# A change to a kernel

A Trainium2 kernel in Tile for eight cores. Each change is traced through the code before it is run; then its result is given, and at the end why.

## The inputs

From the reference program:

~~~python
kernel_name = 'mk_flamingo_gated_d1_seqx_r8_33a254'
~~~

The reference program's inputs, by name, type and shape, before any split over the cores:

~~~text
x: bfloat16 [16, 128, 256]
ctx_2048: bfloat16 [16, 128, 256]
g_xattn: bfloat16 [1]
g_ffn: bfloat16 [1]
L0_xattn_ssm_kernel: bfloat16 [16, 256]
L0_xattn_D: bfloat16 [16]
L0_ffn_Wg: bfloat16 [256, 8]
L0_ffn_W1: bfloat16 [8, 256, 352]
L0_ffn_W3: bfloat16 [8, 256, 352]
L0_ffn_W2: bfloat16 [8, 352, 256]
L0_ffn_sw1: bfloat16 [256, 352]
L0_ffn_sw3: bfloat16 [256, 352]
L0_ffn_sw2: bfloat16 [352, 256]
~~~

## The kernel

This version passes the check below.

~~~python
import numpy as np
import ml_dtypes
from concourse import mybir, bass
G = [list(range(8))]
BF = mybir.dt.bfloat16
HF = mybir.dt.float16
F32 = mybir.dt.float32
F32R = mybir.dt.float32r
U16 = mybir.dt.uint16
U32 = mybir.dt.uint32
ALU = mybir.AluOpType
ACT = mybir.ActivationFunctionType
AX = mybir.AxisListType
ET = mybir.EngineType
EPS = 1e-5
EIGHT = ("core_a", "core_b", "hbm")
def input_shard_spec():
    return {
        "x": (None, EIGHT, None),
        "ctx_2048": (None, EIGHT, None),
        "L0_xattn_ssm_kernel": (EIGHT, None),
        "L0_xattn_D": (EIGHT,),
        "L0_ffn_W1": (EIGHT, None, None),
        "L0_ffn_W3": (EIGHT, None, None),
        "L0_ffn_W2": (EIGHT, None, None),
    }
def kernel(tc, ins, outs):
    nc = tc.nc
    out = outs[0]
    X, C = ins["x"], ins["ctx_2048"]
    V, A, P, T, S = nc.vector, nc.scalar, nc.gpsimd, nc.tensor, nc.sync
    p = np.arange(128)
    b_, j_ = p // 8, p % 8
    before = (b_[:, None] < b_[None, :]).astype(np.float32)
    same = (b_[:, None] == b_[None, :]).astype(np.float32)
    within = same * (j_[:, None] < j_[None, :])
    bfc = np.concatenate([before, same, within - same], 1)
    iok = np.broadcast_to(np.repeat(np.arange(1, 257), 16)[None, :], (128, 4096))
    slot_base = np.broadcast_to((256.0 * np.arange(8) + 1)[None, :, None], (128, 8, 2)).reshape(128, 16)
    reset = np.ones((128, 8, 16), np.float32)
    reset[:, :, 0] = 0
    iotap = 128.0 * np.arange(16)[None, :] + p[:, None] + 1.0
    f32c = np.concatenate([iotap, slot_base, reset.reshape(128, 128)], 1).astype(np.float32)
    c_bf = nc.inline_tensor(bfc.astype(ml_dtypes.bfloat16), name="c_bf")
    c_iok = nc.inline_tensor(iok[0:1].astype(np.float16), name="c_iok")
    c_f = nc.inline_tensor(f32c, name="c_f")
    with (
        tc.sbuf_pool(name="sb", bufs=1) as sb,
        tc.sbuf_pool(name="zp", bufs=4) as zp,
        tc.sbuf_pool(name="slp", bufs=8) as slp,
        tc.psum_pool(name="pst", bufs=2) as pst,
        tc.manual_schedule(engines={ET.PE, ET.DVE, ET.Activation, ET.Pool, ET.SP}),
    ):
        psy_cm = tc.psum_pool(name="psy", bufs=3)
        psy = psy_cm.__enter__()
        def tile(shape, dt, name):
            return sb.tile(shape, dt, name=name)
        kpad = tile([1, 384], BF, "kpad")
        cc_t = tile([128, 2, 256], BF, "cc_t")
        xx_t = tile([128, 2, 256], BF, "xx_t")
        D_bf = tile([128, 2], BF, "D_bf")
        g_bf = tile([128, 2], BF, "g_bf")
        toep = tile([128, 2, 256], BF, "toep")
        K = ins["L0_xattn_ssm_kernel"]
        onesf = tile([128, 128], F32, "onesf")
        warm = tile([128, 512], BF, "warm")
        V.memset(warm[:], 1.0)
        V.memset(kpad[:, 0:128], 0.0)
        k1 = K[1:2, :]
        S.dma_start(out=toep[:, 1, :], in_=bass.AP(k1.tensor, k1.offset - 127, [[1, 128], [1, 256]]))
        S.dma_start(out=xx_t[:, 1, :], in_=X[:, 8:16, :])
        S.dma_start(out=cc_t[:, 1, :], in_=C[:, 8:16, :])
        S.dma_start(out=kpad[:, 128:384], in_=K[0:1, :])
        S.dma_start(out=D_bf[:], in_=ins["L0_xattn_D"][:].unsqueeze(0).broadcast_to([128, 2]))
        S.dma_start(out=g_bf[:, 0:1], in_=ins["g_xattn"][:].unsqueeze(0).broadcast_to([128, 1]))
        S.dma_start(out=cc_t[:, 0, :], in_=C[:, 0:8, :])
        S.dma_start(out=xx_t[:, 0, :], in_=X[:, 0:8, :])
        pre = tile([1, 8], F32, "pre")
        V.memset(onesf[:], 1.0)
        A.activation(pre[:], onesf[0:1, 0:8], ACT.Exp)
        kb = kpad[:, 128:384]
        S.dma_start(out=toep[:, 0, :], in_=bass.AP(kb.tensor, kb.offset - 127, [list(kb.ap[0]), [1, 128], [1, 256]]))
        S.dma_start(out=g_bf[:, 1:2], in_=ins["g_ffn"][:].unsqueeze(0).broadcast_to([128, 1]))
        wg = tile([128, 2, 8], BF, "wg")
        S.dma_start(out=wg[:], in_=ins["L0_ffn_Wg"].rearrange("(c p) e -> p c e", p=128))
        cbf = tile([128, 384], BF, "cbf")
        S.dma_start(out=cbf[:], in_=c_bf[:, :])
        bef, sam, wms = cbf[:, 0:128], cbf[:, 128:256], cbf[:, 256:384]
        cf = tile([128, 160], F32, "cf")
        S.dma_start(out=cf[:], in_=c_f[:, :])
        iotap_t, slotb, rst = cf[:, 0:16], cf[:, 16:32].rearrange("p (e h) -> p e h", e=8), cf[:, 32:160]
        def wload(w1, w3, w2, nm):
            a = tile([128, 2, 352], BF, nm + "1")
            b = tile([128, 2, 352], BF, nm + "3")
            c = tile([128, 3, 256], BF, nm + "2")
            S.dma_start(out=a[:], in_=w1.rearrange("(c p) f -> p c f", p=128))
            S.dma_start(out=b[:], in_=w3.rearrange("(c p) f -> p c f", p=128))
            S.dma_start(out=c[:, 0:2, :], in_=w2[0:256, :].rearrange("(c p) f -> p c f", p=128))
            S.dma_start(out=c[0:96, 2, :], in_=w2[256:352, :])
            return a, b, c
        sw = wload(ins["L0_ffn_sw1"][:, :], ins["L0_ffn_sw3"][:, :], ins["L0_ffn_sw2"][:, :], "s")
        iok_t = tile([128, 256, 16], HF, "iok_t")
        S.dma_start(out=iok_t[:].rearrange("p s k -> p (s k)"), in_=c_iok[0:1, :].broadcast_to([128, 4096]))
        ew = wload(ins["L0_ffn_W1"][0], ins["L0_ffn_W3"][0], ins["L0_ffn_W2"][0], "e")
        xn = tile([128, 2, 256], BF, "xn")
        xn_all = tile([128, 8, 2, 256], BF, "xn_all")
        msk = tile([128, 2, 8], BF, "msk")
        msk_all = tile([128, 8, 2, 8], BF, "msk_all")
        oe = tile([128, 2, 256], BF, "oe")
        oe_all = [tile([128, 8, 128], BF, f"oe_all{i}") for i in range(4)]
        fin = [tile([128, n], BF, f"fin{i}") for i, n in enumerate((128, 128, 128, 128))]
        fin_all = [tile([128, 8, 256], BF, f"fin_all{h}") for h in range(2)]
        I_bf = tile([128, 128], BF, "I_bf")
        I_f = tile([128, 128], F32, "I_f")
        J_bf = tile([128, 128], BF, "J_bf")
        up = tile([128, 128], BF, "up")
        mhalf = tile([128, 2], F32, "mhalf")
        i8 = tile([128, 8], U32, "i8")
        ctr = tile([128, 2, 128], BF, "ctr")
        ones_h = tile([128, 128], HF, "ones_h")
        def select(t, pattern, base, mult, op, init, fill):
            V.memset(t[:], init)
            P.affine_select(out=t[:], in_=t[:], pattern=pattern, base=base, channel_multiplier=mult, compare_op=op, fill=fill)
        select(I_bf, [[-1, 128]], 0, 1, ALU.not_equal, 0.0, 1.0)
        select(up, [[1, 128]], -127, 1, ALU.is_ge, 1.0, 0.0)
        select(J_bf, [[1, 128]], -127, 1, ALU.not_equal, 0.0, 1.0)
        select(I_f, [[-1, 128]], 0, 1, ALU.not_equal, 0.0, 1.0)
        P.memset(mhalf[:], -0.5)
        P.iota(i8[:], pattern=[[1, 8]], base=0, channel_multiplier=0)
        P.memset(ctr[:], -1.0 / 256)
        P.affine_select(out=ctr[:, 0, :], in_=ctr[:, 0, :], pattern=[[-1, 128]], base=0, channel_multiplier=1,
                        compare_op=ALU.not_equal, fill=255.0 / 256)
        P.memset(ones_h[:], 1.0)
        pid = V.partition_id()
        dump = [None]
        def heat(n, cols=256):
            for _ in range(n):
                T.matmul(dump[0][:, 0:cols], warm[:, 0:128], warm[:, 0:cols], start=True, stop=True)
        def new_dump(pool, tag):
            dump[0] = pool.tile([128, 512], F32, name="dump", tag=tag)
        new_dump(psy, "y")
        H = (1, 0)
        cx = [tile([128, 2, 16, 12], BF, f"cx{h}") for h in range(2)]
        ch = [tile([128, 2, 16, 8], BF, f"ch{h}") for h in range(2)]
        cl = [tile([128, 2, 16, 8], BF, f"cl{h}") for h in range(2)]
        qx = [tile([128, 2, 16, 16], F32, f"qx{h}") for h in range(2)]
        def c_transposes(h):
            pt = pst.tile([128, 2, 128], BF, name="pt", tag="pt")
            for lc in range(2):
                T.transpose(pt[:, lc, :], cc_t[:, h, lc * 128:lc * 128 + 128], I_bf[:])
            s = pt[:].rearrange("p c (b j) -> p (c b) j", j=8)
            d = cx[h][:].rearrange("p c b k -> p (c b) k")
            A.copy(d[:, :, 4:12], s)
            A.copy(d[:, :, 0:4], s[:, :, 4:8])
        def c_split(h):
            c = cx[h][:].rearrange("p c b k -> p (c b) k")[:, :, 4:12]
            f = lambda t: t[:].rearrange("p c b j -> p (c b) j")
            V.tensor_scalar(out=f(ch[h]).bitcast(U16), in0=c.bitcast(U16), scalar1=0xFFF0, scalar2=None, op0=ALU.bitwise_and)
            V.tensor_tensor(out=f(cl[h]), in0=c, in1=f(ch[h]), op=ALU.subtract)
        kvt = [[[tile([128, 784], F32R, f"kv{h}{lc}{u}") for u in range(2)] for lc in range(2)] for h in range(2)]
        def kv(engs, h, lc, u):
            c = cx[h][:, lc]
            o = kvt[h][lc][u]
            c4 = c[:, :, 4:12]
            s = (ch if u == 0 else cl)[h][:, lc]
            def win(off, step, n):
                return bass.AP(c4.tensor, c4.offset + off, [list(c4.ap[0]), [step, n], [12, 16], [1, 8]])
            if engs[0]:
                engs[0].tensor_tensor(out=o[:, 0:256].rearrange("p (s b i) -> p s b i", s=2, b=16), in0=win(0, -4, 2),
                                      in1=s.unsqueeze(1).broadcast_to([128, 2, 16, 8]), op=ALU.mult)
            if engs[1]:
                engs[1].tensor_tensor(out=o[:, 256:784].rearrange("p (d b i) -> p d b i", d=3, b=16)[:, :, :, 0:8], in0=win(-1, -1, 3),
                                      in1=s.unsqueeze(1).broadcast_to([128, 3, 16, 8]), op=ALU.mult)
        def dup(h, lc, u):
            o = kvt[h][lc][u][:, 256:784].rearrange("p (g i) -> p g i", i=11)
            A.copy(o[:, :, 8:11], o[:, :, 0:3])
        tt = tile([128, 2, 256], F32R, "tt")
        tl = tile([128, 2, 128], F32R, "tl")
        tm = tile([128, 2, 128], BF, "tm")
        DI = tile([128, 2, 128], BF, "DI")
        tg = tile([128, 2], F32, "tg")
        qs = tile([128, 2, 6], F32, "qs")
        qmv = tile([128, 2, 2], F32, "qmv")
        qve = tile([128, 2], F32, "qve")
        qrs = tile([128, 2], F32, "qrs")
        qn = tile([128, 2, 256], F32, "qn")
        def toep_mask(h):
            V.tensor_tensor(out=tm[:, h, :], in0=toep[:, h, 0:128], in1=up[:], op=ALU.mult)
        def toep_mm(h, tp, part):
            if part == 0:
                T.matmul(tp[:, 128:256], J_bf[:], toep[:, h, 128:256], start=True, stop=True)
                T.matmul(tp[:, 0:128], J_bf[:], tm[:, h, :], start=True, stop=False)
            else:
                T.matmul(tp[:, 0:128], I_bf[:], DI[:, h, :], start=False, stop=True)
                A.copy(tt[:, h, :], tp[:])
        def toep_lo(h, tp):
            V.tensor_tensor(out=tl[:, h, :], in0=tp[:, 0:128], in1=tt[:, h, 0:128].bitcast(F32), op=ALU.subtract)
        def qstats(h):
            V.bn_aggr(qmv[:, h, :], qs[:, h, :])
            V.tensor_scalar(out=qve[:, h:h + 1], in0=qmv[:, h, 1:2], scalar1=EPS, scalar2=None, op0=ALU.add)
            P.tensor_tensor(out=qrs[:, h:h + 1], in0=qve[:, h:h + 1], in1=mhalf[:, 0:1], op=ALU.pow)
        def qnorm(h):
            V.tensor_scalar(out=qrs[:, h:h + 1], in0=qrs[:, h:h + 1], scalar1=tg[:, 0:1], scalar2=None, op0=ALU.mult)
            V.tensor_scalar(out=qn[:, h, :], in0=xx_t[:, h, :], scalar1=qmv[:, h, 0:1], scalar2=qrs[:, h:h + 1], op0=ALU.subtract, op1=ALU.mult)
        def q_transposes(h):
            pt = pst.tile([128, 2, 128], F32, name="ptq", tag="pt")
            for lc in range(2):
                T.transpose(pt[:, lc, :], qn[:, h, lc * 128:lc * 128 + 128], I_f[:])
            d = qx[h][:].rearrange("p c b k -> p (c b) k")
            s = pt[:].rearrange("p c (b j) -> p (c b) j", j=8)
            A.copy(d[:, :, 4:12], s)
            d0, s4 = d[:, :, 0:4], s[:, :, 4:8]
            A.copy(bass.AP(d0.tensor, d0.offset, [list(d0.ap[0]), [16, 32], [12, 2], [1, 4]]),
                   bass.AP(s4.tensor, s4.offset, [list(s4.ap[0]), [8, 32], [-4, 2], [1, 4]]))
        def conv_passes(h, lc):
            m, s, l = tt[:, h, 0:128], tt[:, h, 128:256], tl[:, h, :]
            if lc == 0:
                return [(m, kvt[h][0][0]), (l, kvt[h][0][0]), (m, kvt[h][0][1])]
            return [(s, kvt[h][0][0]), (s, kvt[h][0][1]), (m, kvt[h][1][0]), (l, kvt[h][1][0]), (m, kvt[h][1][1])]
        def conv_tile():
            return psy.tile([128, 4, 256], F32, name="y", tag="y")
        def conv_pass(y, w, k, first, last):
            T.matmul(y[:].rearrange("p s k -> p (s k)")[:, 0:432], w, k[:, 0:432], start=first, stop=last)
            T.matmul(y[:, 2:4, 0:176], w, k[:, 432:784].rearrange("p (d i) -> p d i", d=2), start=first, stop=last)
        def conv(h, lc):
            y = conv_tile()
            ps = conv_passes(h, lc)
            for n, (w, k) in enumerate(ps):
                conv_pass(y, w, k, n == 0, n == len(ps) - 1)
            return y
        def z_tile():
            return zp.tile([128, 9, 128], F32, name="z", tag="z")
        def z_mults(h, lc, z, y, *between):
            q = qx[h][:, lc]
            q0 = q[:, :, 4:12]
            def qv(off, step, n):
                return bass.AP(q0.tensor, q0.offset + off, [list(q0.ap[0]), [step, n], [16, 16], [1, 8]])
            zz = lambda a, b: z[:, a:b].rearrange("p s (b j) -> p s b j", j=8)
            V.tensor_tensor(out=zz(0, 2), in0=y[:, 0, :].rearrange("p (s b j) -> p s b j", s=2, b=16), in1=qv(0, -4, 2), op=ALU.mult)
            if between:
                between[0]()
            y1 = y[:, 1, 0:176]
            def yv(off, step):
                return bass.AP(y1.tensor, y1.offset + off, [list(y1.ap[0]), [step, 3], [11, 16], [1, 8]])
            V.tensor_tensor(out=zz(2, 5), in0=yv(0, 256), in1=qv(-1, -1, 3), op=ALU.mult)
            for f in between[1:]:
                f()
            V.tensor_tensor(out=zz(5, 8), in0=yv(1, 257), in1=qv(1, 1, 3), op=ALU.mult)
        def z_fold(z):
            P.tensor_tensor(out=z[:, 2:5], in0=z[:, 2:5], in1=z[:, 5:8], op=ALU.add)
        def z_sum(h, lc, z, o, n=8):
            T.matmul(o, I_bf[:], xx_t[:, h, lc * 128:lc * 128 + 128], start=True, stop=False)
            for i in range(n):
                T.matmul(o, z[:, i, :], I_f[:], is_transpose=True, start=False, stop=(i == n - 1))
        x1 = tile([128, 2, 256], F32, "x1")
        x1T = tile([128, 2, 128], F32, "x1T")
        xs = tile([128, 2, 2, 6], F32, "xs")
        mv = tile([128, 2, 2], F32, "mv")
        rs = tile([128, 2], F32, "rs")
        lg = tile([128, 2, 8], F32, "lg")
        lmax = tile([128, 2, 8], F32, "lmax")
        idx = tile([128, 2, 8], U32, "idx")
        nm = tile([128, 2], F32, "nm")
        ex = tile([128, 2, 8], F32, "ex")
        se = tile([128, 2], F32, "se")
        gate = tile([128, 2], F32, "gate")
        wgc = tile([128, 2, 8], F32, "wgc")
        def x_transposes(h, dst):
            pt = pst.tile([128, 2, 128], BF, name="ptx", tag="pt")
            for lc in range(2):
                T.transpose(pt[:, lc, :], xx_t[:, h, lc * 128:lc * 128 + 128], I_bf[:])
            for lc in range(2):
                A.copy(dst[lc], pt[:, lc, :])
        def centred_router(pw):
            for o in range(2):
                for i in range(2):
                    T.matmul(pw[:, o, :], ctr[:, 0 if i == o else 1, :], wg[:, i, :], start=(i == 0), stop=(i == 1))
        def logit_mm(h, lc, pl):
            T.matmul(pl[:], x1T[:, lc, :], wgc[:, lc, :], start=(lc == 0), stop=(lc == 1))
        def x1_transpose(h, lc):
            pt = pst.tile([128, 128], F32, name="ptx1", tag="pt")
            T.transpose(pt[:], x1[:, h, lc * 128:lc * 128 + 128], I_f[:])
            A.copy(x1T[:, lc, :], pt[:])
        def row_rs(h):
            P.tensor_tensor(out=rs[:, h:h + 1], in0=mv[:, h, 1:2], in1=mhalf[:, 0:1], op=ALU.pow)
        def add_eps(h):
            V.tensor_scalar(out=mv[:, h, 1:2], in0=mv[:, h, 1:2], scalar1=EPS, scalar2=None, op0=ALU.add)
        def gate_exp(h):
            A.activation(ex[:, h, :], lg[:, h, :], ACT.Exp, bias=nm[:, h:h + 1], scale=rs[:, h:h + 1], accum_out=se[:, h:h + 1])
        fin_outs = [fin_all[0][:], fin_all[1][:]]
        with tc.collective(replica_groups=G, shared_outs=[xn_all[:], msk_all[:], *[t[:] for t in oe_all]] + fin_outs, sems=9) as cc:
            def gather(dst, src, sem):
                cc.remote_dma_broadcast_einops(dst, src, remote_sem=cc.sems[sem], repeat="R p f -> S p R f")
            tp1 = pst.tile([128, 256], F32, name="tp", tag="pt")
            heat(9)
            toep_mask(1)
            V.bn_stats(qs[:, 1, :], xx_t[:, 1, :])
            qstats(1)
            toep_mm(1, tp1, 0)
            heat(2)
            c_transposes(1)
            c_split(1)
            P.tensor_tensor(out=DI[:], in0=I_bf[:].unsqueeze(1).broadcast_to([128, 2, 128]), in1=D_bf[:].unsqueeze(2).broadcast_to([128, 2, 128]), op=ALU.mult)
            A.activation(tg[:, 0:1], g_bf[:, 0:1], ACT.Tanh)
            kv((P, P), 1, 0, 1)
            heat(7)
            toep_mm(1, tp1, 1)
            kv((V, V), 1, 0, 0)
            qnorm(1)
            dup(1, 0, 0)
            heat(3)
            y10 = conv_tile()
            (p0, p1, p2) = conv_passes(1, 0)
            c_transposes(0)
            conv_pass(y10, *p0, True, False)
            dup(1, 0, 1)
            q_transposes(1)
            toep_lo(1, tp1)
            kv((V, V), 1, 1, 0)
            kv((P, P), 1, 1, 1)
            conv_pass(y10, *p1, False, False)
            conv_pass(y10, *p2, False, True)
            dup(1, 1, 0)
            c_split(0)
            toep_mask(0)
            tp0 = pst.tile([128, 256], F32, name="tp", tag="pt")
            y11 = conv_tile()
            ps11 = conv_passes(1, 1)
            conv_pass(y11, *ps11[0], True, False)
            conv_pass(y11, *ps11[1], False, False)
            toep_mm(0, tp0, 0)
            dup(1, 1, 1)
            toep_mm(0, tp0, 1)
            conv_pass(y11, *ps11[2], False, False)
            conv_pass(y11, *ps11[3], False, False)
            conv_pass(y11, *ps11[4], False, True)
            kv((P, P), 0, 0, 1)
            z10, z11, z00, z01 = (z_tile() for _ in range(4))
            def q0_stats():
                V.bn_stats(qs[:, 0, :], xx_t[:, 0, :])
            z_mults(1, 0, z10, y10, q0_stats, lambda: V.bn_aggr(qmv[:, 0, :], qs[:, 0, :]))
            V.tensor_scalar(out=qve[:, 0:1], in0=qmv[:, 0, 1:2], scalar1=EPS, scalar2=None, op0=ALU.add)
            kv((V, V), 0, 0, 0)
            P.tensor_tensor(out=qrs[:, 0:1], in0=qve[:, 0:1], in1=mhalf[:, 0:1], op=ALU.pow)
            dup(0, 0, 1)
            px10 = pst.tile([128, 144], F32, name="px10", tag="pt")
            z_sum(1, 0, z10, px10[:, 0:128])
            pw = px10[:, 128:144].rearrange("p (o e) -> p o e", o=2)
            centred_router(pw)
            dup(0, 0, 0)
            A.copy(x1[:, 1, 0:128], px10[:, 0:128])
            A.copy(wgc[:], pw)
            kv((P, P), 0, 1, 0)
            kv((None, P), 0, 1, 1)
            V.tensor_scalar(out=qrs[:, 0:1], in0=qrs[:, 0:1], scalar1=tg[:, 0:1], scalar2=None, op0=ALU.mult)
            V.tensor_scalar(out=qn[:, 0, :], in0=xx_t[:, 0, :], scalar1=qmv[:, 0, 0:1], scalar2=qrs[:, 0:1], op0=ALU.subtract, op1=ALU.mult)
            toep_lo(0, tp0)
            y00 = conv_tile()
            ps00 = conv_passes(0, 0)
            conv_pass(y00, *ps00[0], True, False)
            conv_pass(y00, *ps00[2], False, False)
            q_transposes(0)
            dup(0, 1, 0)
            conv_pass(y00, *ps00[1], False, True)
            x_transposes(0, [z00[:, 8, :], z01[:, 8, :]])
            z_mults(1, 1, z11, y11)
            kv((V, None), 0, 1, 1)
            y01 = conv_tile()
            ps01 = conv_passes(0, 1)
            conv_pass(y01, *ps01[0], True, False)
            conv_pass(y01, *ps01[1], False, False)
            A.activation(tg[:, 1:2], g_bf[:, 1:2], ACT.Tanh)
            conv_pass(y01, *ps01[2], False, False)
            conv_pass(y01, *ps01[3], False, False)
            dup(0, 1, 1)
            conv_pass(y01, *ps01[4], False, True)
            z_fold(z11)
            z_mults(0, 0, z00, y00)
            P.tensor_tensor(out=z00[:, 0:4], in0=z00[:, 0:4], in1=z00[:, 4:8], op=ALU.add)
            P.tensor_tensor(out=z00[:, 0:2], in0=z00[:, 0:2], in1=z00[:, 2:4], op=ALU.add)
            P.tensor_tensor(out=z00[:, 0], in0=z00[:, 0], in1=z00[:, 1], op=ALU.add)
            V.bn_stats(xs[:, 1, 0, :], x1[:, 1, 0:128])
            z_mults(0, 1, z01, y01)
            x1_transpose(1, 0)
            px11 = pst.tile([128, 128], F32, name="px11", tag="pt")
            z_sum(1, 1, z11, px11[:], 5)
            A.copy(x1[:, 1, 128:256], px11[:])
            V.bn_stats(xs[:, 1, 1, :], x1[:, 1, 128:256])
            zr = tile([128, 128], F32, "zr")
            V.tensor_reduce(out=zr[:], in_=z01[:, 2:9].rearrange("p s k -> p k s"), axis=AX.X, op=ALU.add)
            pl0 = psy.tile([128, 8], F32, name="pl0", tag="y")
            parts = [(z00[:, 8], 0), (z01[:, 0], 1), (z01[:, 1], 1), (z00[:, 0], 0), (zr[:], 1)]
            def logit_part(i):
                u, lc = parts[i]
                T.matmul(pl0[:], u, wgc[:, lc, :], start=(i == 0), stop=(i == 4))
            logit_part(0)
            logit_part(1)
            x1_transpose(1, 1)
            pl1 = pst.tile([128, 8], F32, name="pl", tag="pt")
            logit_part(2)
            logit_mm(1, 0, pl1)
            logit_mm(1, 1, pl1)
            logit_part(3)
            logit_part(4)
            pxy = [psy.tile([128, 128], F32, name=f"pxy{i}", tag="y") for i in range(2)]
            z_sum(0, 0, z00, pxy[0][:], 1)
            for i, u in enumerate((z01[:, 0], z01[:, 1], zr[:])):
                T.matmul(pxy[1][:], u, I_f[:], is_transpose=True, start=(i == 0), stop=(i == 2))
            V.max(lmax[:, 1, :], pl1[:])
            V.bn_aggr(mv[:, 1, :], xs[:, 1])
            V.max_index(idx[:, 1, :], lmax[:, 1, :], pl1[:])
            add_eps(1)
            V.tensor_tensor(out=msk[:, 1, :], in0=i8[:], in1=idx[:, 1, 0:1].broadcast_to([128, 8]), op=ALU.is_equal)
            V.max(lmax[:, 0, :], pl0[:])
            V.max_index(idx[:, 0, :], lmax[:, 0, :], pl0[:])
            V.tensor_tensor(out=msk[:, 0, :], in0=i8[:], in1=idx[:, 0, 0:1].broadcast_to([128, 8]), op=ALU.is_equal)
            row_rs(1)
            gather(msk_all[:].rearrange("p c h e -> p c (h e)"), msk[:].rearrange("p h e -> p (h e)"), 0)
            def x_norm(h):
                V.tensor_scalar(out=xn[:, h, :], in0=x1[:, h, :], scalar1=mv[:, h, 0:1], scalar2=rs[:, h:h + 1], op0=ALU.subtract, op1=ALU.mult)
            x_norm(1)
            for lc in range(2):
                V.bn_stats(xs[:, 0, lc, :], pxy[lc][:])
            A.copy(lg[:, 1, :], pl1[:])
            for lc in range(2):
                A.copy(x1[:, 0, lc * 128:lc * 128 + 128], pxy[lc][:])
            A.copy(lg[:, 0, :], pl0[:])
            V.bn_aggr(mv[:, 0, :], xs[:, 0])
            gather(xn_all[:, :, 1, :], xn[:, 1, :], 1)
            cc.wait_inc(cc.sems[0], 16, acquire=[msk_all[:]])
            mo = tile([128, 16], BF, "mo")
            sc16 = tile([128, 16], BF, "sc16")
            posm = tile([128, 16], HF, "posm")
            Pk = tile([128, 256, 16], BF, "Pk")
            mt = tile([128, 8, 16], BF, "mt")
            scan = tile([128, 8, 16], BF, "scan")
            V.tensor_copy(mo[:], msk_all[:].rearrange("p c h e -> p (c h) e")[:, :, bass.ds(pid, 1)].rearrange("p k o -> p (k o)"))
            add_eps(0)
            row_rs(0)
            nmr = tile([128, 1], F32, "nmr")
            P.tensor_scalar(out=nmr[:], in0=mv[:, 0, 0:1], scalar1=rs[:, 0:1], scalar2=-1.0, op0=ALU.mult, op1=ALU.mult)
            for h in H:
                P.tensor_scalar(out=nm[:, h:h + 1], in0=lmax[:, h, 0:1], scalar1=rs[:, h:h + 1], scalar2=-1.0, op0=ALU.mult, op1=ALU.mult)
            V.tensor_tensor_scan(out=sc16[:], data0=onesf[:, 0:16], data1=mo[:], initial=0.0, op0=ALU.mult, op1=ALU.add)
            xnT = tile([128, 2, 256], BF, "xnT")
            def own_transposes(h):
                pt = pst.tile([128, 2, 128], BF, name="ptn", tag="pt")
                for dc in range(2):
                    T.transpose(pt[:, dc, :], xn[:, h, dc * 128:dc * 128 + 128], I_bf[:])
                A.copy(xnT[:, :, h * 128:h * 128 + 128], pt[:])
            new_dump(pst, "pt")
            heat(11, 128)
            own_transposes(1)
            A.activation(xn[:, 0, :], x1[:, 0, :], ACT.Identity, bias=nmr[:], scale=rs[:, 0:1])
            gather(xn_all[:, :, 0, :], xn[:, 0, :], 2)
            cc.wait_inc(cc.sems[1], 16, acquire=[xn_all[:, :, 1, :]])
            cc.wait_inc(cc.sems[2], 16, acquire=[xn_all[:, :, 0, :]])
            heat(4, 128)
            pm16 = dump[0][:, 256:272]
            T.matmul(pm16, wms, mo[:], start=True, stop=False)
            T.matmul(pm16, bef, sc16[:, 15:16].broadcast_to([128, 16]), start=False, stop=False)
            T.matmul(pm16, sam, sc16[:], start=False, stop=True)
            def hidden_mm(w, rhs, f, n0, n, ph):
                m = 128 if f < 2 else 96
                for u in range(2):
                    for dc in range(2):
                        T.matmul(ph[0:m, u, :], w[u][:, dc, f * 128:f * 128 + m], rhs[:, dc, n0:n0 + n], start=(dc == 0), stop=(dc == 1))
            def hidden_act(f, n, ph):
                m = 128 if f < 2 else 96
                sl = slp.tile([128, 256], F32, name="sl", tag="sl")
                A.activation(sl[0:m, 0:n], ph[0:m, 0, :], ACT.Silu)
                return sl
            def hidden_mul(hT, f, n0, n, ph, sl):
                m = 128 if f < 2 else 96
                V.tensor_tensor(out=hT[0:m, f, n0:n0 + n], in0=ph[0:m, 1, :], in1=sl[0:m, 0:n], op=ALU.mult)
            def ffn_out(w, hT, po, t, a=0, b=256):
                for f in range(3):
                    m = 128 if f < 2 else 96
                    T.matmul(po[:], hT[0:m, f, t * 128:t * 128 + 128], w[2][0:m, f, a:b], start=(f == 0), stop=(f == 2))
            psy_cm.__exit__(None, None, None)
            psf_cm = tc.psum_pool(name="psf", bufs=6)
            psf = psf_cm.__enter__()
            shT = tile([128, 3, 256], BF, "shT")
            def shared_hidden(h, f0, nf):
                ph = psf.tile([128, nf, 2, 128], F32, name=f"ph{h}{f0}", tag="y")
                for f in range(nf):
                    hidden_mm(sw, xnT, f0 + f, h * 128, 128, ph[:, f])
                return ph
            def shared_act(h, f0, nf, ph):
                m = 128 if f0 < 2 else 96
                sl = slp.tile([128, 2, 128], F32, name="sl", tag="sl")
                A.activation(sl[0:m, 0:nf, :], ph[0:m, :, 0, :], ACT.Silu)
                return sl
            def shared_mul(h, f0, nf, ph, sl):
                m = 128 if f0 < 2 else 96
                V.tensor_tensor(out=shT[0:m, f0:f0 + nf, h * 128:h * 128 + 128], in0=ph[0:m, :, 1, :], in1=sl[0:m, 0:nf, :], op=ALU.mult)
            sh1 = [(1, f0, nf, shared_hidden(1, f0, nf)) for f0, nf in ((0, 2), (2, 1))]
            V.scalar_tensor_tensor(out=posm[:].rearrange("p (h c) -> p c h", h=2), in0=pm16.rearrange("p (c h) -> p c h", h=2), scalar=1.0,
                                   in1=mo[:].rearrange("p (c h) -> p c h", h=2), op0=ALU.add, op1=ALU.mult)
            def onehots(s, h):
                V.tensor_tensor(out=Pk[:, s * 128:s * 128 + 128, h * 8:h * 8 + 8], in0=posm[:, h * 8:h * 8 + 8].unsqueeze(1).broadcast_to([128, 128, 8]),
                                in1=iok_t[:, s * 128:s * 128 + 128, h * 8:h * 8 + 8], op=ALU.is_equal)
            onehots(0, 1)
            onehots(1, 1)
            V.tensor_copy(mt[:], msk_all[:].rearrange("p c h e -> p e (c h)"))
            onehots(0, 0)
            gate_exp(1)
            gate_exp(0)
            A.activation(pre[:], onesf[0:1, 0:8], ACT.Silu)
            V.tensor_tensor_scan(out=scan[:].rearrange("p e k -> p (e k)"), data0=rst, data1=mt[:].rearrange("p e k -> p (e k)"),
                                 initial=0.0, op0=ALU.mult, op1=ALU.add)
            onehots(1, 0)
            sl1 = [shared_act(*u) for u in sh1]
            shared_mul(*sh1[0], sl1[0])
            xdT = tile([128, 2, 256], BF, "xdT")
            ehT = tile([128, 3, 256], BF, "ehT")
            order = [(c, h) for h in H for c in range(8)]
            def dispatch(s, pd, ks):
                for n in ks:
                    c, h = order[n]
                    for dc in range(2):
                        T.matmul(pd[dc], xn_all[:, c, h, dc * 128:dc * 128 + 128], Pk[:, s * 128:s * 128 + 128, h * 8 + c], start=(n == 0), stop=(n == 15))
            def evac(s, pd):
                for dc in range(2):
                    A.copy(xdT[:, dc, s * 128:s * 128 + 128], pd[dc])
            pd = [[psf.tile([128, 128], F32, name=f"pd{s}{dc}", tag="y") for dc in range(2)] for s in range(2)]
            pd = [[t[:] for t in u] for u in pd]
            dispatch(0, pd[0], range(8))
            dispatch(1, pd[1], range(8))
            own_transposes(0)
            pp = pst.tile([128, 8, 16], F32, name="pp", tag="pt")
            T.matmul(pp[:], wms, mt[:], start=True, stop=False)
            T.matmul(pp[:], bef, scan[:, :, 15:16].broadcast_to([128, 8, 16]), start=False, stop=False)
            T.matmul(pp[:], sam, scan[:], start=False, stop=True)
            own_m = mt[:].rearrange("p e (c h) -> p e c h", h=2)[:, :, bass.ds(pid, 1), :]
            own_p = pp[:].rearrange("p e (c h) -> p e c h", h=2)[:, :, bass.ds(pid, 1), :]
            own = tile([128, 8, 2], F32, "own")
            keep = tile([128, 8, 2], F32, "keep")
            V.tensor_tensor(out=own[:], in0=own_p, in1=slotb, op=ALU.add)
            V.scalar_tensor_tensor(out=keep[:], in0=own_p, scalar=256.0, in1=own_m, op0=ALU.is_lt, op1=ALU.mult)
            V.reciprocal(gate[:], se[:])
            V.tensor_tensor(out=own[:], in0=own[:], in1=keep[:], op=ALU.mult)
            shared_mul(*sh1[1], sl1[1])
            sid = tile([128, 2], F32, "sid")
            V.tensor_reduce(out=sid[:], in_=own[:].rearrange("p e h -> p h e"), axis=AX.X, op=ALU.add)
            V.tensor_scalar(out=gate[:], in0=gate[:], scalar1=tg[:, 1:2], scalar2=None, op0=ALU.mult)
            dg = tile([128, 2, 128], HF, "dg")
            for h in range(2):
                V.tensor_scalar(out=dg[:, h, :], in0=I_bf[:], scalar1=sid[:, h:h + 1], scalar2=None, op0=ALU.mult)
            dispatch(0, pd[0], range(8, 16))
            evac(0, pd[0])
            dispatch(1, pd[1], range(8, 13))
            ps_ = pst.tile([128, 256], F32, name="ps_", tag="pt")
            sl_bc = tile([128, 256], HF, "sl_bc")
            Q = tile([128, 16, 256], BF, "Q")
            half = [[2 * e + s for e in range(8)] for s in range(2)]
            def make_q(ks, eng=V):
                for k in ks:
                    eng.tensor_scalar(out=Q[:, k, :], in0=sl_bc[:], scalar1=iotap_t[:, k:k + 1], scalar2=None, op0=ALU.is_equal)
            def expert_hidden(s):
                phs = [psf.tile([128, 2, 128], F32, name=f"pe{f}", tag="y") for f in range(3)]
                sl = []
                for f in range(3):
                    hidden_mm(ew, xdT, f, s * 128, 128, phs[f])
                    sl.append(hidden_act(f, 128, phs[f]))
                return phs, sl
            def expert_mul(s, phs, sl):
                for f in range(3):
                    hidden_mul(ehT, f, s * 128, 128, phs[f], sl[f])
            oe_sems = (3, 4, 7, 8)
            def expert_out(s, i):
                pe = pst.tile([128, 128], F32, name=f"pe{s}{i}", tag="pt")
                ffn_out(ew, ehT, pe, s, i * 128, i * 128 + 128)
                A.copy(oe[:, s, i * 128:i * 128 + 128], pe[:])
                gather(oe_all[2 * s + i][:], oe[:, s, i * 128:i * 128 + 128], oe_sems[2 * s + i])
            T.matmul(ps_[:], ones_h[:], dg[:].rearrange("p h t -> p (h t)"), start=True, stop=True)
            A.copy(sl_bc[:], ps_[:])
            e0 = expert_hidden(0)
            dispatch(1, pd[1], range(13, 16))
            evac(1, pd[1])
            make_q(half[0][0:1])
            make_q(half[0][6:8], P)
            expert_mul(0, *e0)
            sh0 = [(0, 0, 2, shared_hidden(0, 0, 2))]
            sl0 = shared_act(*sh0[0])
            expert_out(0, 0)
            make_q(half[1][7:8], P)
            make_q(half[0][1:5])
            shared_mul(*sh0[0], sl0)
            e1 = expert_hidden(1)
            expert_out(0, 1)
            expert_mul(1, *e1)
            sh0.append((0, 2, 1, shared_hidden(0, 2, 1)))
            make_q(half[0][5:6])
            base = tile([128, 2, 256], F32, "base")
            def shared_out(h):
                po = psf.tile([128, 256], F32, name=f"po{h}", tag="y")
                ffn_out(sw, shT, po, h)
                return po
            pieces = [(0, 0, 128), (0, 128, 256), (1, 0, 128), (1, 128, 256)]
            pm = [psf.tile([128, 128], F32, name=f"pm{i}", tag="y") for i in range(4)]
            def combine(i, s, ns=range(8)):
                h, a, b = pieces[i]
                src = oe_all[2 * s + i % 2]
                for n in ns:
                    T.matmul(pm[i][:], Q[:, half[s][n], h * 128:h * 128 + 128], src[:, n, :], start=(s == 0 and n == 0), stop=(s == 1 and n == 7))
            sl0 = shared_act(*sh0[1])
            po1 = shared_out(1)
            expert_out(1, 0)
            expert_out(1, 1)
            shared_mul(*sh0[1], sl0)
            make_q(half[1][0:6])
            for i, sem in enumerate(oe_sems):
                cc.wait_inc(cc.sems[sem], 16, acquire=[oe_all[i][:]])
            combine(0, 0)
            po0 = shared_out(0)
            A.activation(base[:, 1, :], po1[:], ACT.Identity, scale=tg[:, 1:2])
            P.tensor_tensor(out=base[:, 1, :], in0=base[:, 1, :], in1=x1[:, 1, :], op=ALU.add)
            V.scalar_tensor_tensor(out=base[:, 0, :], in0=po0[:], scalar=tg[:, 1:2], in1=x1[:, 0, :], op0=ALU.mult, op1=ALU.add)
            make_q(half[1][6:7])
            def finish(i):
                h, a, b = pieces[i]
                combine(i, 1)
                V.scalar_tensor_tensor(out=fin[i][:], in0=pm[i][:], scalar=gate[:, h:h + 1], in1=base[:, h, a:b], op0=ALU.mult, op1=ALU.add)
                cc.remote_dma_broadcast_einops(
                    fin_all[h][:, :, a:b], fin[i][:].rearrange_multi_partition("(b j) l -> b j l", j=8),
                    remote_sem=cc.sems[5 + h], repeat="R b j l -> S (b R) j l")
            combine(2, 0)
            combine(1, 0, range(0, 4))
            finish(0)
            combine(1, 0, range(4, 8))
            finish(1)
            finish(2)
            combine(3, 0)
            finish(3)
            for h in range(2):
                cc.wait_inc(cc.sems[5 + h], 32, acquire=[fin_all[h][:]])
            psf_cm.__exit__(None, None, None)
        for h in range(2):
            (S if h == 0 else A).dma_start(out=out.rearrange("b (c h j) l -> h (b c) (j l)", h=2, j=8)[h], in_=fin_all[h][:].rearrange("p j l -> p (j l)"))
~~~

## The check

Each version is built for the chip and then run in the instruction-level simulator with its race detector on. The run must end, and the outputs must be finite and agree with the reference within bounds. A version can fail by a data race, a semaphore race, a deadlock, NaN or inf, wrong values, a read of memory that it has not written, or a refusal by the build. The simulator fills memory that was never written with NaN and refuses most reads of bytes that still belong to an earlier tile. Tile gives a tile its slot at its first write; tiles of one tag take their slots in the order in which the code first writes them, while other ready work may be reordered; a deadlock over slots is found when the kernel is built. The race detector takes semaphore waits and drains, with what follows from them, as order. Queue order serves between TensorE's matmuls and transposes, except in the row-tile case below; on another engine it does not order a compute instruction's write after an earlier compute instruction's read, whatever the distance. It also counts as data races, when nothing orders them, two engines on one PSUM bank and 32-partition quadrant, reads included; two matmuls from different row tiles of one tiling mode into one bank and quadrant; and two Pool instructions in which different Q7 cores both read or both write the same 16 partitions, the cores being counted from each operand's start partition. A wait on an engine's compute instruction covers its earlier compute instructions. Most reads of SBUF or PSUM bytes last written under another tensor's name are refused, padding included.

## Change 1, to the kernel above

~~~diff
--- before.py
+++ after.py
@@ -406,6 +406,8 @@
             z_sum(0, 0, z00, pxy[0][:], 1)
             for i, u in enumerate((z01[:, 0], z01[:, 1], zr[:])):
                 T.matmul(pxy[1][:], u, I_f[:], is_transpose=True, start=(i == 0), stop=(i == 2))
+            for lc in range(2):
+                A.copy(x1[:, 0, lc * 128:lc * 128 + 128], pxy[lc][:])
             V.max(lmax[:, 1, :], pl1[:])
             V.bn_aggr(mv[:, 1, :], xs[:, 1])
             V.max_index(idx[:, 1, :], lmax[:, 1, :], pl1[:])
@@ -421,10 +423,6 @@
             x_norm(1)
             for lc in range(2):
                 V.bn_stats(xs[:, 0, lc, :], pxy[lc][:])
-            A.copy(lg[:, 1, :], pl1[:])
-            for lc in range(2):
-                A.copy(x1[:, 0, lc * 128:lc * 128 + 128], pxy[lc][:])
-            A.copy(lg[:, 0, :], pl0[:])
             V.bn_aggr(mv[:, 0, :], xs[:, 0])
             gather(xn_all[:, :, 1, :], xn[:, 1, :], 1)
             cc.wait_inc(cc.sems[0], 16, acquire=[msk_all[:]])
@@ -449,17 +447,15 @@
                     T.transpose(pt[:, dc, :], xn[:, h, dc * 128:dc * 128 + 128], I_bf[:])
                 A.copy(xnT[:, :, h * 128:h * 128 + 128], pt[:])
             new_dump(pst, "pt")
-            heat(11, 128)
+            heat(6, 128)
             own_transposes(1)
+            A.copy(lg[:, 1, :], pl1[:])
+            A.copy(lg[:, 0, :], pl0[:])
             A.activation(xn[:, 0, :], x1[:, 0, :], ACT.Identity, bias=nmr[:], scale=rs[:, 0:1])
             gather(xn_all[:, :, 0, :], xn[:, 0, :], 2)
             cc.wait_inc(cc.sems[1], 16, acquire=[xn_all[:, :, 1, :]])
             cc.wait_inc(cc.sems[2], 16, acquire=[xn_all[:, :, 0, :]])
-            heat(4, 128)
-            pm16 = dump[0][:, 256:272]
-            T.matmul(pm16, wms, mo[:], start=True, stop=False)
-            T.matmul(pm16, bef, sc16[:, 15:16].broadcast_to([128, 16]), start=False, stop=False)
-            T.matmul(pm16, sam, sc16[:], start=False, stop=True)
+            heat(5, 128)
             def hidden_mm(w, rhs, f, n0, n, ph):
                 m = 128 if f < 2 else 96
                 for u in range(2):
@@ -494,7 +490,12 @@
             def shared_mul(h, f0, nf, ph, sl):
                 m = 128 if f0 < 2 else 96
                 V.tensor_tensor(out=shT[0:m, f0:f0 + nf, h * 128:h * 128 + 128], in0=ph[0:m, :, 1, :], in1=sl[0:m, 0:nf, :], op=ALU.mult)
-            sh1 = [(1, f0, nf, shared_hidden(1, f0, nf)) for f0, nf in ((0, 2), (2, 1))]
+            sh1 = [(1, 2, 1, shared_hidden(1, 2, 1))]
+            pm16 = dump[0][:, 256:272]
+            T.matmul(pm16, wms, mo[:], start=True, stop=False)
+            T.matmul(pm16, bef, sc16[:, 15:16].broadcast_to([128, 16]), start=False, stop=False)
+            T.matmul(pm16, sam, sc16[:], start=False, stop=True)
+            sh1.append((1, 0, 2, shared_hidden(1, 0, 2)))
             V.scalar_tensor_tensor(out=posm[:].rearrange("p (h c) -> p c h", h=2), in0=pm16.rearrange("p (c h) -> p c h", h=2), scalar=1.0,
                                    in1=mo[:].rearrange("p (c h) -> p c h", h=2), op0=ALU.add, op1=ALU.mult)
             def onehots(s, h):
~~~

### Trace

1. Hunks in order.
- Hunk 1 adds two ACT copies, `pxy[lc]` to `x1[:, 0, ...]`, right after the `pxy` matmuls (psy, tag "y").
- Hunk 2 removes those copies and both `lg` copies (`pl1` in pst tag "pt", `pl0` in psy tag "y") from behind `x_norm(1)`.
- Hunk 3 cuts `heat(11, 128)` to 6, places the two `lg` copies after `own_transposes(1)`, cuts `heat(4, 128)` to `heat(5, 128)` in effect, and removes the `pm16` matmuls there.
- Hunk 4 builds `sh1` as (2,1), then the `pm16` matmuls, then (0,2).

2. Hunk 1: are the sources complete? `z_sum(0, 0, z00, pxy[0][:], 1)` and the three-transpose loop end with `stop=True` before the copies. `x1[:, 0, :]` has no earlier reader; its later readers are the `ACT.Identity` activation and the `base` add. `V.bn_stats(xs[:, 0, lc, :], pxy[lc][:])` reads the same banks from VectorE. ScalarE and VectorE reads of one bank and quadrant collide on this chip, but Tile serializes a same-bank pair of engines within a tensor. That closes it.

3. Hunk 2: does anything read `lg` before its new place? The readers are `gate_exp(1)` and `gate_exp(0)`, after `onehots(0, 0)`, so both copies still precede them. `pl0` lives in psy, and `psy_cm.__exit__` comes after the new `A.copy(lg[:, 0, :], pl0[:])`. The six psf tiles therefore find all psy readers already issued.

4. Hunk 3: `pl1` is in pst, opened with `bufs=2`, tag "pt". First writes in that tag near here are: `ptx1` (1,0), `px11`, `ptx1` (1,1), `pl1`, `dump` from `new_dump(pst, "pt")`, then `ptn` of `own_transposes(1)`. With slots a and b, `ptx1`(1,0) is a, `px11` is b, `ptx1`(1,1) is a, `pl1` is b. `dump` then takes a, after `A.copy(x1T[:, 1, :], pt[:])`.

5. Which slot can `ptn` take? Slot a holds `dump`, whose last reader is the `posm` instruction through `pm16 = dump[0][:, 256:272]`, far below. Slot b holds `pl1`. Its VectorE readers `V.max` and `V.max_index` are done, but its last reader is now `A.copy(lg[:, 1, :], pl1[:])`. Before the change that copy stood ahead of `new_dump`, so b was free. Now it stands behind `own_transposes(1)`.

6. Is there a cycle? `own_transposes` writes `ptn` with two `T.transpose`, then issues `A.copy(xnT[...], pt[:])`. The transposes wait for b; b waits for the `lg` copy; in ACT code order that copy is behind the `xnT` copy, which waits for the transposes. With PE in code order too, the cycle closes unless the ACT copy of `lg` is moved ahead of the `xnT` copy.

7. Could it be moved? Its inputs are ready, and Tile may reorder ready work in general. The kernel however opens `tc.manual_schedule(engines={ET.PE, ET.DVE, ET.Activation, ET.Pool, ET.SP})`, which names ACT and PE. Its body is not printed; its name, and code interleaved by hand with `heat` filler, point to each engine keeping code order. Under that order no third slot exists and nothing breaks the cycle. If ACT may be reordered, the copy slips forward and the slot frees.

8. Hunk 4: is the pairing kept after the swap? `sh1` holds (1,2,1,ph) then (1,0,2,ph). `sl1 = [shared_act(*u) for u in sh1]` follows the same order, and `shared_mul(*sh1[0], sl1[0])` and `shared_mul(*sh1[1], sl1[1])` pair correctly. `m` is 96 for `f0=2` and 128 for `f0=0`, as written by `hidden_mm`. Both multiplies precede `shared_out(1)`.

9. Is `pm16` whole? `heat` writes columns 0:128 with `start=True`; the three `pm16` matmuls use 256:272 with start, middle, stop, and no heat lies between them. The Trainium skill's PSUM page says a first matmul clears written bits over the bank, not data, so the accumulation stands. `mo` and `sc16` are written well before. The `psf` matmul ahead of it uses another bank.

10. Weighing: values, pairing and PSUM flags hold. The one fault is the slot cycle at `ptn`, certain on every schedule that keeps ACT and PE in code order and found when slots are assigned in the build. The remaining uncertainty is whether manual scheduling permits the `lg` copy to pass the `xnT` copy. The forecast is a deadlock over tag "pt".

Verdict before the run: it deadlocks (chance of passing: 27 in 100).

### Result

The version deadlocked.

~~~text
concourse.bass_interp.DeadlockException: Deadlock detected!
Tile ptn_494 (needed by I-495, InstMatmult from kernel.py::447) is waiting for a slot of tag 'pt' of pool 'pst' (bufs=2); all of that tag's slots are held by dump_487, pl_441.
If the tiles on a line above must be live at the same time, raise bufs= for their tag or give some of them another tag.
Core 0, ins I-496, InstMatmult from kernel.py::447 deadlocked waiting for instruction I-495, InstMatmult from kernel.py::447 to start in instruction I-496
Core 0, ins I-497, InstTensorCopy from kernel.py::448 deadlocked waiting for instruction I-495, InstMatmult from kernel.py::447 to complete in instruction I-497
Core 0, ins I-497, InstTensorCopy from kernel.py::448 deadlocked waiting for instruction I-496, InstMatmult from kernel.py::447 to complete in instruction I-497
Core 0, ins I-498, InstTensorCopy from kernel.py::452 deadlocked waiting for instruction I-497, InstTensorCopy from kernel.py::448 to start in instruction I-498
Core 0, ins I-499, InstTensorCopy from kernel.py::453 deadlocked waiting for instruction I-498, InstTensorCopy from kernel.py::452 to start in instruction I-499
Core 0, ins I-500, InstActivation from kernel.py::454 deadlocked waiting for instruction I-499, InstTensorCopy from kernel.py::453 to start in instruction I-500
Core 0, ins I-501, InstRemoteDMABroadcastHostgenTriggerAnt from kernel.py::293 deadlocked waiting for instruction I-500, InstActivation from kernel.py::454 to complete in instruction I-501
Core 0, ins I-502, InstRemoteWaitInc from kernel.py::456 deadlocked waiting for instruction I-501, InstRemoteDMABroadcastHostgenTriggerAnt from kernel.py::293 to start in instruction I-502
Core 0, ins I-503, InstRemoteWaitInc from kernel.py::457 deadlocked waiting for instruction I-501, InstRemoteDMABroadcastHostgenTriggerAnt from kernel.py::293 to complete in instruction I-503
Core 0, ins I-503, InstRemoteWaitInc from concourse/k
~~~

## Trying a fix

Steps 5 and 6 hold: `ptn_494` finds `dump_487` and `pl_441` in both "pt" slots; I-495 starves I-497 (line 448), behind which I-498 (line 452), the `pl1` copy, queues. The message is cut. The repair must issue that copy before the `xnT` copy; `pl0` needs no move.

~~~diff
--- before.py
+++ after.py
@@ -449,6 +449,6 @@
             new_dump(pst, "pt")
             heat(6, 128)
+            A.copy(lg[:, 1, :], pl1[:])
             own_transposes(1)
-            A.copy(lg[:, 1, :], pl1[:])
             A.copy(lg[:, 0, :], pl0[:])
             A.activation(xn[:, 0, :], x1[:, 0, :], ACT.Identity, bias=nmr[:], scale=rs[:, 0:1])
~~~

The `pl1` copy now waits only for finished matmuls and the VectorE reads, so its slot frees before `ptn`. The `pl0` copy still precedes the first `psf` tile and needs nothing from it. The two `sh1` tiles and four `pd` tiles still fill exactly six `psf` slots, and `posm` frees `dump` before `pp`. The remaining risk is a second fault hidden in the reordered `sh1` and `pm16` lines, which looks small. Chance of passing: 91 in 100.

The patched version passed the check.

The run confirms that issuing the `pl1` copy ahead of the `xnT` copy breaks the cycle, and the check found no second fault behind it; the patched version was not run on a chip. The patch cures the fault for the check and adds no wait beyond need. It gives up one part of the change, the `pl1` copy behind `own_transposes(1)`. Ahead of `new_dump(pst, "pt")` would be another place to mend. The word "must" before the patch is too strong: the message also offers another tag for one of the tiles, which was not tried.

## Why change 1 failed

A new tile of a full tag waits until one of the tiles that hold its slots has had its last use. The build deadlocks when, for every one of them, that last use stands behind work that waits for the new tile. Here the `pl1` copy stood behind the `xnT` copy, and `posm`, the last reader of `dump`, needs the `pm16` matmuls, which stand behind the transposes into `ptn` on TensorE. The rule comes from the message and the code. Before the change `A.copy(lg[:, 1, :], pl1[:])` stood ahead of `new_dump(pst, "pt")`, so nothing in its path depended on `ptn`.

On a chip. The build stops while the instructions are being ordered, so no program exists and nothing reaches a chip.

The trace in hindsight. The deciding steps, 4, 5 and 6, hold.

Step 1 is false in "cuts `heat(4, 128)` to `heat(5, 128)`": the count rises from 4 to 5.

Step 3 is false in "The six psf tiles": six is the number of slots (`bufs=6`), and more tiles than six use them in turn.

Step 7 rested on a guess about `tc.manual_schedule`, whose body is not printed. The message bears it out: the `pl1` copy waits for the `xnT` copy to start, so ScalarE kept code order there. The run of the patched version agrees, since swapping the `pl1` copy with the call of `own_transposes(1)` was enough. It also supports steps 8 and 9 on the order of `sh1` and on `pm16`.

To carry over. When a tile's last reader moves later under a manual schedule, list the tiles of its tag first written before the new place and check that each of them finds one of the `bufs` slots freed without passing through an instruction that itself waits for that tile.
